# Single-core transformer block in raw engine code: layer norm, strided causal attention and top-1 expert MLP, with routing lists built on chip and a software-pipelined main loop

A Trainium2 kernel in raw Bass, reviewed for correctness before it was run.

## The reference

~~~python
import numpy as np
import jax
import jax.numpy as jnp
def _softmax(x, axis=-1):
    return jax.nn.softmax(x, axis=axis)
def _gelu(x):
    return jax.nn.gelu(x, approximate=True)
def _silu(x):
    return jax.nn.silu(x)
def _sigmoid(x):
    return jax.nn.sigmoid(x)
def _layernorm(x, axis=-1, eps=1e-05):
    m = jnp.mean(x, axis=axis, keepdims=True)
    v = jnp.var(x, axis=axis, keepdims=True)
    return (x - m) / jnp.sqrt(v + eps)
def _scatter_add(tgt, idx, src, axis=0):
    return tgt.at[idx].add(src)
def _segment_sum(src, seg, n):
    return jax.ops.segment_sum(src, seg, n)
kernel_name = 'mk_prb_d1_jaxref_r4_53ed4b'
def setup_inputs(seed: int=0):
    np.random.seed(seed)
    _w = jnp.asarray
    def _L0_attn_setup():
        import jax, jax.numpy as jnp
        import numpy as np
        W_SEG = 512
        R = 4
        OFFSET = 0
        H = 16
        C = 256
        M = W_SEG // R
        def _mha(xi, w_in, b_in, w_out, b_out):
            b, s, m, c = xi.shape
            dh = c // H
            qkv = jnp.einsum('bsmc,ec->bsme', xi, w_in) + b_in
            q, k, v = jnp.split(qkv, 3, axis=-1)
            q = q.reshape(b, s, m, H, dh)
            k = k.reshape(b, s, m, H, dh)
            v = v.reshape(b, s, m, H, dh)
            scores = jnp.einsum('bsqhd,bskhd->bshqk', q, k) / jnp.sqrt(jnp.asarray(dh, xi.dtype))
            causal = jnp.tril(jnp.ones((m, m), dtype=bool))
            scores = jnp.where(causal, scores, jnp.asarray(-1000000000.0, xi.dtype))
            p = jax.nn.softmax(scores, axis=-1)
            o = jnp.einsum('bshqk,bskhd->bsqhd', p, v).reshape(b, s, m, c)
            return jnp.einsum('bsmc,oc->bsmo', o, w_out) + b_out
        key = jax.random.key(seed)
        k1, k2, k3, k4, k5 = jax.random.split(key, 5)
        x = jax.random.normal(k1, (4, 2048, C), dtype=jnp.float32)
        w_in = jax.random.normal(k2, (3 * C, C), dtype=jnp.float32) * C ** (-0.5)
        b_in = jnp.zeros((3 * C,), dtype=jnp.float32)
        w_out = jax.random.normal(k3, (C, C), dtype=jnp.float32) * C ** (-0.5)
        b_out = jnp.zeros((C,), dtype=jnp.float32)
        return {'x': x, 'w_in': w_in, 'b_in': b_in, 'w_out': w_out, 'b_out': b_out}
    _L0_attn_in = _L0_attn_setup()
    def _L0_ffn_setup():
        import jax, jax.numpy as jnp
        import numpy as np
        B, K, D = (128, 32, 256)
        E = 32
        H = int(D * 0.25)
        def _rsqrt_uniform(key, shape, d):
            bound = d ** (-0.5)
            return jax.random.uniform(key, shape, jnp.float32, -bound, bound)
        key = jax.random.key(seed)
        ks = jax.random.split(key, 7)
        return {'x': jax.random.normal(ks[0], (B, K, D), jnp.float32), 'router_w': _rsqrt_uniform(ks[1], (E, D), D), 'router_b': _rsqrt_uniform(ks[2], (E,), D), 'weights1': _rsqrt_uniform(ks[3], (E, D, H), H), 'bias1': _rsqrt_uniform(ks[4], (E, H), H), 'weights2': _rsqrt_uniform(ks[5], (E, H, D), D), 'bias2': _rsqrt_uniform(ks[6], (E, D), D)}
    _L0_ffn_in = _L0_ffn_setup()
    _d = {'L0_attn_x': _L0_attn_in['x'], 'L0_attn_w_in': _L0_attn_in['w_in'], 'L0_attn_b_in': _L0_attn_in['b_in'], 'L0_attn_w_out': _L0_attn_in['w_out'], 'L0_attn_b_out': _L0_attn_in['b_out'], 'L0_ffn_router_w': _L0_ffn_in['router_w'], 'L0_ffn_router_b': _L0_ffn_in['router_b'], 'L0_ffn_weights1': _L0_ffn_in['weights1'], 'L0_ffn_bias1': _L0_ffn_in['bias1'], 'L0_ffn_weights2': _L0_ffn_in['weights2'], 'L0_ffn_bias2': _L0_ffn_in['bias2']}
    _x0 = _d['L0_attn_x']
    _d['L0_attn_x'] = jax.random.normal(jax.random.fold_in(jax.random.key(seed), 1), (4, 2048, 256), dtype=_x0.dtype)
    del _x0
    return _d
def reference(L0_attn_x, L0_attn_w_in, L0_attn_b_in, L0_attn_w_out, L0_attn_b_out, L0_ffn_router_w, L0_ffn_router_b, L0_ffn_weights1, L0_ffn_bias1, L0_ffn_weights2, L0_ffn_bias2):
    def _L0_attn_ref(x, w_in, b_in, w_out, b_out):
        import jax, jax.numpy as jnp
        import numpy as np
        W_SEG = 512
        R = 4
        OFFSET = 0
        H = 16
        C = 256
        M = W_SEG // R
        def _mha(xi, w_in, b_in, w_out, b_out):
            b, s, m, c = xi.shape
            dh = c // H
            qkv = jnp.einsum('bsmc,ec->bsme', xi, w_in) + b_in
            q, k, v = jnp.split(qkv, 3, axis=-1)
            q = q.reshape(b, s, m, H, dh)
            k = k.reshape(b, s, m, H, dh)
            v = v.reshape(b, s, m, H, dh)
            scores = jnp.einsum('bsqhd,bskhd->bshqk', q, k) / jnp.sqrt(jnp.asarray(dh, xi.dtype))
            causal = jnp.tril(jnp.ones((m, m), dtype=bool))
            scores = jnp.where(causal, scores, jnp.asarray(-1000000000.0, xi.dtype))
            p = jax.nn.softmax(scores, axis=-1)
            o = jnp.einsum('bshqk,bskhd->bsqhd', p, v).reshape(b, s, m, c)
            return jnp.einsum('bsmc,oc->bsmo', o, w_out) + b_out
        b, n, c = x.shape
        s = n // W_SEG
        xr = x.reshape(b, s, W_SEG, c)
        xi = xr[:, :, OFFSET::R, :]
        oi = _mha(xi, w_in, b_in, w_out, b_out)
        out = jnp.zeros_like(xr).at[:, :, OFFSET::R, :].set(oi)
        return out.reshape(b, n, c)
    def _L0_ffn_ref(x, router_w, router_b, weights1, bias1, weights2, bias2):
        import jax, jax.numpy as jnp
        import numpy as np
        B, K, D = (128, 32, 256)
        E = 32
        H = int(D * 0.25)
        def _rsqrt_uniform(key, shape, d):
            bound = d ** (-0.5)
            return jax.random.uniform(key, shape, jnp.float32, -bound, bound)
        b, k, d = x.shape
        x_flat = x.reshape(-1, d)
        n = x_flat.shape[0]
        logits = x_flat @ router_w.T + router_b
        routed_idx = jnp.argmax(logits, axis=-1)
        def expert_mlp(w1, b1, w2, b2):
            h = jax.nn.relu(x_flat @ w1 + b1)
            return jax.nn.relu(h @ w2 + b2)
        y_all = jax.vmap(expert_mlp)(weights1, bias1, weights2, bias2)
        out_flat = y_all[routed_idx, jnp.arange(n)]
        return out_flat.reshape(b, k, d)
    x = L0_attn_x
    xn = _layernorm(x, axis=-1)
    x = x + _L0_attn_ref(xn, L0_attn_w_in, L0_attn_b_in, L0_attn_w_out, L0_attn_b_out) + _L0_ffn_ref(xn, L0_ffn_router_w, L0_ffn_router_b, L0_ffn_weights1, L0_ffn_bias1, L0_ffn_weights2, L0_ffn_bias2)
    return x
_drawn_inputs = setup_inputs
def setup_inputs(seed=0):
    import zlib
    import numpy as np
    out = dict(_drawn_inputs(seed))
    spreads = {'L0_attn_b_in': (0.0, 0.1), 'L0_attn_b_out': (0.0, 0.1)}
    factors = {'L0_ffn_bias1': 5.807}
    for name, (base, spread) in spreads.items():
        noise = np.random.default_rng([zlib.crc32(name.encode()), seed]).standard_normal(out[name].shape)
        drawn = base * np.exp(spread * noise) if base else spread * noise
        out[name] = jnp.asarray(drawn.astype(out[name].dtype))
    for name, factor in factors.items():
        out[name] = (out[name] * factor).astype(out[name].dtype)
    return out
~~~

## The kernel

A first version; none has passed the check yet.

The kernel normalises all 8192 tokens, routes each to one of 32 experts, and builds on chip a list of 96 expert-pure tiles of 128 token slots. A 16-trip main loop then gathers, normalises, runs the MLP on and scatters three pairs of tiles per trip. The attention of one 128-row segment per trip is interleaved with this, its last stages running one trip late. Attention results are kept in SBUF and added onto every fourth output row by one accumulating DMA at the end. All ordering uses monotonic semaphores whose wait values are computed from the loop register.

~~~python
from contextlib import ExitStack
import concourse.bass as bass
from concourse import mybir
FP32 = mybir.dt.float32
BF16 = mybir.dt.bfloat16
I32 = mybir.dt.int32
ALU = mybir.AluOpType
ACT = mybir.ActivationFunctionType
AX = mybir.AxisListType
P = 128
D = 256
C = D // P
R = 4
NSEG = 16
NTOK = NSEG * P * R
NH = 16
DH = D // NH
E = 32
HID = D // 4
T = NTOK // P
SLOTS = 3
NPAIR = NSEG * SLOTS
NTILE = 2 * NPAIR
NIDX = NTILE + 2 * SLOTS
U1 = 4
BANKS = 4
SETUP = 23
NEG = -1e9
FAR = 1048576.0
EPS = 1e-5
assert NTILE >= T + E - 1
def head_of(j, n):
    return 8 * (n // 2) + 2 * j + n % 2
def build(nc, x, consts, w_in, b_qk, b_v, w_out, b_out, r_w, r_b, w1, b1, w2, b2, out):
    ctx = ExitStack()
    with ctx:
        def sb(name, shape, dt=FP32):
            return ctx.enter_context(nc.sbuf_tensor(name, shape, dt))
        def sem(name):
            return ctx.enter_context(nc.semaphore(name))
        ident = sb("ident", [P, P])
        identb = sb("identb", [P, P], BF16)
        causal = sb("causal", [P, P], BF16)
        before = sb("before", [P, P], BF16)
        onesb = sb("onesb", [P, P], BF16)
        zeros = sb("zeros", [P, NTILE], BF16)
        iota_i = sb("iota_i", [P, P], I32)
        iota = sb("iota", [P, P])
        part_i = sb("part_i", [P, 1], I32)
        part = sb("part", [P, 1])
        rank_i = sb("rank_i", [P, E], I32)
        rank = sb("rank", [P, E])
        tok_i = sb("tok_i", [P, T], I32)
        tok1 = sb("tok1", [P, T])
        halves = sb("halves", [P, 5])
        eps = sb("eps", [P, 4])
        power = sb("power", [P, 4])
        w_in_s = sb("w_in_s", [P, C, 3 * D])
        b_qk_s = sb("b_qk_s", [P, 2 * C])
        q_bias = sb("q_bias", [P, C])
        k_bias = sb("k_bias", [P, C, 2])
        b_v_s = sb("b_v_s", [P, D])
        w_out_s = sb("w_out_s", [P, C, D])
        b_out_s = sb("b_out_s", [P, D])
        r_w_s = sb("r_w_s", [P, C, E])
        r_b_s = sb("r_b_s", [P, E])
        w1_s = sb("w1_s", [P, C, E * HID])
        w2_s = sb("w2_s", [HID + 1, E * D])
        b1_rep = sb("b1_rep", [3 * E, HID])
        b1_hi = sb("b1_hi", [3 * E, HID], BF16)
        b1_rest = sb("b1_rest", [3 * E, HID])
        b1_mid = sb("b1_mid", [3 * E, HID], BF16)
        b1_low = sb("b1_low", [3 * E, HID])
        b1_sum = sb("b1_sum", [3 * E, HID])
        b1_part = sb("b1_part", [3 * E, HID], BF16)
        b1_s = sb("b1_s", [P, E * HID], BF16)
        xin = sb("xin", [P, U1, R, D])
        st1 = sb("st1", [P, R, 6])
        mv1 = sb("mv1", [P, U1, R, 2])
        sd1 = sb("sd1", [P, U1, R])
        rs1 = sb("rs1", [P, U1, R])
        xn1 = sb("xn1", [P, 2, R, D])
        xT1 = sb("xT1", [P, 2, C, R, P])
        xTa = sb("xTa", [P, NSEG, C, P])
        lg = sb("lg", [P, R, E])
        lmax = sb("lmax", [P, R])
        hit = sb("hit", [P, R, E])
        first = sb("first", [P, R])
        onehot = sb("onehot", [P, E, T])
        count = sb("count", [P, E, T])
        place = sb("place", [P, E, T])
        ends = sb("ends", [P, E + 1])
        rowtot = sb("rowtot", [P, E], BF16)
        cnt_i = sb("cnt_i", [P, E], I32)
        til_i = sb("til_i", [P, E], I32)
        til = sb("til", [P, E])
        cum = sb("cum", [P, E])
        offs = sb("offs", [P, E])
        base0 = sb("base0", [P, E])
        base = sb("base", [P, E])
        past = sb("past", [P, E])
        te0 = sb("te0", [P, 1])
        te1 = sb("te1", [P, 1])
        te_i = sb("te_i", [1, P], I32)
        pos = sb("pos", [P, T])
        pos_i = sb("pos_i", [P, T], I32)
        tile_i = sb("tile_i", [P, T], I32)
        slot_i = sb("slot_i", [P, T], I32)
        tile_f = sb("tile_f", [P, T])
        slot_f = sb("slot_f", [P, T])
        at_slot = sb("at_slot", [P, 2, 4, P])
        slot_col = sb("slot_col", [P, 2, 4])
        tok_at = sb("tok_at", [P, 2, 4, NTILE])
        empty = sb("empty", [P, NTILE])
        sfar = sb("sfar", [P, NTILE])
        gidx = sb("gidx", [P, NIDX], I32)
        sidx = sb("sidx", [P, NTILE], I32)
        gcol = sb("gcol", [P, SLOTS, 2], I32)
        scol = sb("scol", [P, SLOTS, 2], I32)
        xg = sb("xg", [P, SLOTS, 2, D])
        st2 = sb("st2", [P, 2, 6])
        mv2 = sb("mv2", [P, SLOTS, 2, 2])
        sd2 = sb("sd2", [P, SLOTS, 2])
        rs2 = sb("rs2", [P, SLOTS, 2])
        xn2 = sb("xn2", [P, SLOTS, 2, D])
        xT2 = sb("xT2", [P, C, 2, P])
        hid = sb("hid", [P, 2, HID])
        hT = sb("hT", [HID + 1, 2, P])
        yb = sb("yb", [P, SLOTS, 2, D])
        xa = sb("xa", [P, C, P])
        qT = sb("qT", [P, C, P])
        kT = sb("kT", [P, C, 2, P])
        v = sb("v", [P, NH, DH + 1])
        nmax = sb("nmax", [P, NH])
        rsum = sb("rsum", [P, NH])
        on = sb("on", [P, NH, DH])
        oT = sb("oT", [P, C, P])
        att = sb("att", [P, NSEG + 1, D])
        probs = count[:, :, :].rearrange("p e t -> p (e t)").rearrange("p (n k) -> p n k", k=P)
        probsT = place[:, :, :].rearrange("p e t -> p (e t)").rearrange("p (n k) -> p n k", k=P)
        bank = [ctx.enter_context(nc.psum_tensor(f"bank{i}", [P, 512], FP32)) for i in range(8)]
        b_att, b_xT, b_h, b_y = bank[4], bank[5], bank[6], bank[7]
        x_seg = x.rearrange("b (s p r) c -> (b s) p (r c)", p=P, r=R)
        out_rows = out.rearrange("b n c -> (b n) c")
        x_rows = x.rearrange("b n c -> (b n) c")
        att_rows = out.rearrange("b (s p r) c -> p (b s) r c", p=P, r=R)[:, :, 0, :]
        passed_dve = sem("passed_dve")
        passed_pe = sem("passed_pe")
        passed_pool = sem("passed_pool")
        pool_set = sem("pool_set")
        const_in = sem("const_in")
        w_attn_in = sem("w_attn_in")
        w_rout_in = sem("w_rout_in")
        w_exp_in = sem("w_exp_in")
        b1_in = sem("b1_in")
        b1_split = sem("b1_split")
        b1_laid = sem("b1_laid")
        bias_made = sem("bias_made")
        x_in = [sem(f"x_in{u}") for u in range(U1)]
        st1_done = sem("st1_done")
        mv1_done = sem("mv1_done")
        sd1_done = sem("sd1_done")
        rs1_done = sem("rs1_done")
        xn1_done = sem("xn1_done")
        tr1_done = sem("tr1_done")
        xT1_done = sem("xT1_done")
        xTa_done = sem("xTa_done")
        lg_psum = sem("lg_psum")
        lg_done = sem("lg_done")
        rt_step = sem("rt_step")
        oh_done = sem("oh_done")
        dsp = sem("dsp")
        tot_ready = sem("tot_ready")
        tot_psum = sem("tot_psum")
        te_ready = sem("te_ready")
        te_psum = sem("te_psum")
        te_done = sem("te_done")
        pos_done = sem("pos_done")
        slot_oh = sem("slot_oh")
        slot_set = sem("slot_set")
        tok_done = sem("tok_done")
        list_mm = sem("list_mm")
        idx_done = sem("idx_done")
        gcol_set = sem("gcol_set")
        scol_set = sem("scol_set")
        gathered = [sem(f"gathered{s}") for s in range(SLOTS)]
        scattered = [sem(f"scattered{s}") for s in range(SLOTS)]
        st2_done = sem("st2_done")
        mv2_done = sem("mv2_done")
        sd2_done = sem("sd2_done")
        rs2_done = sem("rs2_done")
        xn2_done = sem("xn2_done")
        tr2_done = sem("tr2_done")
        xT2_done = sem("xT2_done")
        h_psum = sem("h_psum")
        h_done = sem("h_done")
        hT_psum = sem("hT_psum")
        hT_done = sem("hT_done")
        y_psum = sem("y_psum")
        y_done = sem("y_done")
        att_set = sem("att_set")
        xa_in = sem("xa_in")
        v_psum = sem("v_psum")
        v_done = sem("v_done")
        qk_psum = sem("qk_psum")
        qk_done = sem("qk_done")
        s_psum = sem("s_psum")
        max_done = sem("max_done")
        exp_done = sem("exp_done")
        pt_psum = sem("pt_psum")
        pt_even = sem("pt_even")
        pt_odd = sem("pt_odd")
        o_psum = sem("o_psum")
        rs_done = sem("rs_done")
        on_done = sem("on_done")
        oT_psum = sem("oT_psum")
        oT_done = sem("oT_done")
        r_psum = sem("r_psum")
        att_done = sem("att_done")
        added = sem("added")
        block = ctx.enter_context(nc.Block())
        @block.sync
        def _(sp):
            def load_x(k, u):
                sp.dma_start(xin[:, u, :, :].rearrange("p r c -> p (r c)"), x_seg[k]).then_inc(x_in[u], 16)
            load_x(0, 0)
            sp.dma_start(r_w_s[:, :, :], r_w).then_inc(w_rout_in, 16)
            sp.dma_start(r_b_s[:, :], r_b.rearrange("(a e) -> a e", a=1).broadcast_to([P, E])).then_inc(w_rout_in, 16)
            sp.dma_start(halves[:, :], consts).then_inc(const_in, 16)
            for u in range(1, U1):
                load_x(u, u)
            sp.dma_start(b_qk_s[:, :], b_qk).then_inc(const_in, 16)
            for n in range(3):
                sp.dma_start(b1_rep[n * E:(n + 1) * E, :], b1).then_inc(b1_in, 16)
            sp.dma_start(w_in_s[:, :, :], w_in).then_inc(w_attn_in, 16)
            sp.dma_start(w_out_s[:, :, :], w_out).then_inc(w_attn_in, 16)
            sp.dma_start(b_v_s[:, :], b_v.rearrange("(a n) -> a n", a=1).broadcast_to([P, D])).then_inc(w_attn_in, 16)
            sp.dma_start(b_out_s[:, :], b_out.rearrange("(a n) -> a n", a=1).broadcast_to([P, D])).then_inc(w_attn_in, 16)
            with sp.Fori(0, NSEG // U1 - 1) as i:
                for u in range(U1):
                    sp.wait_ge(xn1_done, i * U1 + u + 1)
                    sp.dma_start(xin[:, u, :, :].rearrange("p r c -> p (r c)"),
                                 x_seg[bass.ds(i * U1 + u + U1, 1)].rearrange("a p n -> (a p) n")).then_inc(x_in[u], 16)
            sp.wait_ge(b1_split, 9)
            sp.wait_ge(pool_set, SETUP)
            for n in range(3):
                sp.dma_start(b1_s[n:n + 1, :].rearrange("a (e h) -> a e h", e=E),
                             b1_part[n * E:(n + 1) * E, :]).then_inc(b1_laid, 16)
            sp.dma_start(w1_s[:, :, :], w1).then_inc(w_exp_in, 16)
            sp.dma_start(w2_s[0:HID, :], w2).then_inc(w_exp_in, 16)
            sp.dma_start(w2_s[HID:HID + 1, :], b2.rearrange("(a e) n -> a (e n)", a=1)).then_inc(w_exp_in, 16)
            sp.wait_ge(xTa_done, NSEG)
            with sp.Fori(0, NSEG) as i:
                sp.wait_ge(v_psum, i)
                sp.wait_ge(qk_psum, i)
                sp.dma_start(xa[:, :, :].rearrange("p c n -> p (c n)"),
                             xTa[:, bass.ds(i, 1), :, :].rearrange("p a c n -> p (a c n)")).then_inc(xa_in, 16)
        @block.gpsimd
        def _(pool):
            done = [0]
            def step(ins):
                done[0] += 1
                ins.then_inc(pool_set, 1)
            splits = [0]
            def split(ins):
                splits[0] += 1
                ins.then_inc(b1_split, 1)
                pool.wait_ge(b1_split, splits[0])
            step(pool.memset(eps[:, :], EPS))
            step(pool.memset(power[:, :], -0.5))
            step(pool.memset(ident[:, :], 0.0))
            pool.wait_ge(pool_set, 3)
            step(pool.affine_select(out=ident[:, :], in_=ident[:, :], compare_op=ALU.not_equal, fill=1.0,
                                    base=0, pattern=[[-1, P]], channel_multiplier=1))
            step(pool.iota(rank_i[:, :], [[-1, E]], base=E, channel_multiplier=0))
            pool.wait_ge(pool_set, 5)
            step(pool.tensor_copy(rank[:, :], rank_i[:, :]))
            def others():
                step(pool.memset(causal[:, :], 0.0))
                step(pool.memset(before[:, :], 1.0))
                step(pool.memset(onesb[:, :], 1.0))
                step(pool.memset(zeros[:, :], 0.0))
                step(pool.iota(iota_i[:, :], [[1, P]], base=0, channel_multiplier=0))
                step(pool.iota(part_i[:, :], [[0, 1]], base=0, channel_multiplier=1))
                step(pool.iota(tok_i[:, :].rearrange("p (s r) -> p s r", r=R), [[P * R, NSEG], [1, R]], base=1,
                               channel_multiplier=R))
                step(pool.memset(b1_s[:, :], 0.0))
                step(pool.memset(gidx[:, NTILE:NIDX], 0.0))
                step(pool.memset(ends[:, 0:1], 0.0))
                step(pool.memset(v[:, :, :], 1.0))
                pool.wait_ge(pool_set, done[0])
                step(pool.tensor_copy(identb[:, :], ident[:, :]))
                step(pool.affine_select(out=causal[:, :], in_=causal[:, :], compare_op=ALU.is_ge, fill=NEG,
                                        base=0, pattern=[[-1, P]], channel_multiplier=1))
                step(pool.affine_select(out=before[:, :], in_=before[:, :], compare_op=ALU.is_gt, fill=0.0,
                                        base=0, pattern=[[1, P]], channel_multiplier=-1))
                step(pool.tensor_copy(iota[:, :], iota_i[:, :]))
                step(pool.tensor_copy(part[:, :], part_i[:, :]))
                step(pool.tensor_copy(tok1[:, :], tok_i[:, :]))
                pool.wait_ge(b1_in, 48)
                pool.wait_ge(const_in, 32)
                split(pool.tensor_copy(b1_hi[:, :], b1_rep[:, :]))
                split(pool.tensor_tensor(b1_rest[:, :], b1_rep[:, :], b1_hi[:, :], ALU.subtract))
                split(pool.tensor_copy(b1_mid[:, :], b1_rest[:, :]))
                split(pool.tensor_tensor(b1_low[:, :], b1_rest[:, :], b1_mid[:, :], ALU.subtract))
                split(pool.tensor_scalar(b1_sum[:, :], b1_hi[:, :], halves[0:3 * E, 2:3], None, ALU.mult))
                split(pool.tensor_scalar(b1_rest[:, :], b1_mid[:, :], halves[0:3 * E, 3:4], None, ALU.mult))
                split(pool.tensor_tensor(b1_sum[:, :], b1_sum[:, :], b1_rest[:, :], ALU.add))
                split(pool.tensor_scalar(b1_low[:, :], b1_low[:, :], halves[0:3 * E, 4:5], None, ALU.mult))
                split(pool.tensor_tensor(b1_part[:, :], b1_sum[:, :], b1_low[:, :], ALU.add))
            others()
            assert done[0] == SETUP
            with pool.Fori(0, NSEG // U1) as i:
                for u in range(U1):
                    k = i * U1 + u
                    pool.wait_ge(mv1_done, k + 1)
                    pool.tensor_tensor(sd1[:, u, :], mv1[:, u, :, 1], eps[:, :], ALU.add).then_inc(sd1_done, 1)
                    pool.wait_ge(sd1_done, k + 1)
                    pool.tensor_tensor(rs1[:, u, :], sd1[:, u, :], power[:, :], ALU.pow).then_inc(rs1_done, 1)
                    pool.wait_ge(rs1_done, k + 1)
                    pool.wait_ge(tr1_done, k - 1 if u else k)
                    pool.sem_inc(passed_pool, 1)
                    for r in range(R):
                        last = pool.tensor_scalar(xn1[:, u % 2, r, :], xin[:, u, r, :], mv1[:, u, r, 0:1],
                                                  rs1[:, u, r:r + 1], ALU.subtract, ALU.mult)
                    last.then_inc(xn1_done, 1)
            pool.wait_ge(pos_done, 1)
            with pool.Fori(0, T // 8) as i:
                for u in range(2):
                    n = i * 2 + u
                    pool.wait_ge(list_mm, n)
                    pool.tensor_copy(slot_col[:, u, :], slot_f[:, bass.ds(n * 4, 4)]).then_inc(slot_set, 1)
                    pool.wait_ge(slot_set, n + 1)
                    pool.sem_inc(passed_pool, 1)
                    for m in range(4):
                        last = pool.tensor_scalar(at_slot[:, u, m, :], iota[:, :], slot_col[:, u, m:m + 1], None,
                                                  ALU.is_equal)
                    last.then_inc(slot_oh, 1)
            def gather(s, n):
                for t in range(2):
                    pool.indirect_dma_start(out=xg[:, s, t, :], out_offset=None, in_=x_rows[:, :],
                                            in_offset=bass.IndirectOffsetOnAxis(ap=gcol[:, s, t:t + 1], axis=0))\
                        .then_inc(gathered[s], 16)
            pool.wait_ge(idx_done, 1)
            for s in range(SLOTS):
                pool.tensor_copy(gcol[:, s, :], gidx[:, 2 * s:2 * s + 2]).then_inc(gcol_set, 1)
            pool.wait_ge(gcol_set, SLOTS)
            for s in range(SLOTS):
                gather(s, s)
            pool.wait_ge(mv2_done, 1)
            pool.tensor_tensor(sd2[:, 0, :], mv2[:, 0, :, 1], eps[:, 0:2], ALU.add).then_inc(sd2_done, 1)
            pool.wait_ge(sd2_done, 1)
            pool.tensor_tensor(rs2[:, 0, :], sd2[:, 0, :], power[:, 0:2], ALU.pow).then_inc(rs2_done, 1)
            with pool.Fori(0, NSEG) as i:
                for s in range(SLOTS):
                    n = i * SLOTS + s
                    s1 = (s + 1) % SLOTS
                    pool.wait_ge(mv2_done, n + 2)
                    pool.tensor_tensor(sd2[:, s1, :], mv2[:, s1, :, 1], eps[:, 0:2], ALU.add).then_inc(sd2_done, 1)
                    pool.wait_ge(sd2_done, n + 2)
                    pool.tensor_tensor(rs2[:, s1, :], sd2[:, s1, :], power[:, 0:2], ALU.pow).then_inc(rs2_done, 1)
                    pool.wait_ge(scattered[s], i * 32)
                    pool.tensor_copy(scol[:, s, :], sidx[:, bass.ds(n * 2, 2)]).then_inc(scol_set, 1)
                    pool.wait_ge(gathered[s], i * 32 + 32)
                    pool.tensor_copy(gcol[:, s, :], gidx[:, bass.ds(n * 2 + 2 * SLOTS, 2)]).then_inc(gcol_set, 1)
                    pool.wait_ge(scol_set, n + 1)
                    pool.wait_ge(gcol_set, n + 1 + SLOTS)
                    pool.wait_ge(y_done, n + 1)
                    pool.sem_inc(passed_pool, 1)
                    for t in range(2):
                        pool.indirect_dma_start(out=out_rows[:, :],
                                                out_offset=bass.IndirectOffsetOnAxis(ap=scol[:, s, t:t + 1], axis=0),
                                                in_=yb[:, s, t, :], in_offset=None, bounds_check=NTOK - 1,
                                                oob_is_err=False).then_inc(scattered[s], 16)
                    gather(s, n)
            for s in range(SLOTS):
                pool.wait_ge(scattered[s], 32 * NSEG)
                pool.wait_ge(gathered[s], 32 * NSEG + 32)
            pool.wait_ge(att_done, NSEG + 1)
            pool.dma_start(att_rows, att[:, 1:NSEG + 1, :], accum_op=ALU.add).then_inc(added, 16)
            pool.wait_ge(added, 16)
        @block.vector
        def _(dve):
            dve.wait_ge(pool_set, 6)
            dve.wait_ge(w_rout_in, 32)
            with dve.Fori(0, NSEG // U1) as i:
                for u in range(U1):
                    k = i * U1 + u
                    dve.wait_ge(x_in[u], i * 16 + 16)
                    for r in range(R):
                        last = dve.bn_stats(st1[:, r, :], xin[:, u, r, :])
                    last.then_inc(st1_done, 1)
                    dve.wait_ge(st1_done, k + 1)
                    dve.sem_inc(passed_dve, 1)
                    for r in range(R):
                        last = dve.bn_aggr(mv1[:, u, r, :], st1[:, r, :])
                    last.then_inc(mv1_done, 1)
                    dve.wait_ge(lg_psum, k + 1)
                    dve.tensor_tensor(lg[:, :, :], bank[4][:, 0:R * E].rearrange("p (r e) -> p r e", r=R),
                                      r_b_s[:, None, :].broadcast_to([P, R, E]), ALU.add).then_inc(lg_done, 1)
                    dve.wait_ge(lg_done, k + 1)
                    dve.reduce_max(lmax[:, :], lg[:, :, :], AX.X).then_inc(rt_step, 1)
                    dve.wait_ge(rt_step, k * 4 + 1)
                    dve.tensor_tensor(hit[:, :, :], lg[:, :, :], lmax[:, :, None].broadcast_to([P, R, E]),
                                      ALU.is_equal).then_inc(rt_step, 1)
                    dve.wait_ge(rt_step, k * 4 + 2)
                    dve.tensor_tensor(hit[:, :, :], hit[:, :, :], rank[:, None, :].broadcast_to([P, R, E]),
                                      ALU.mult).then_inc(rt_step, 1)
                    dve.wait_ge(rt_step, k * 4 + 3)
                    dve.reduce_max(first[:, :], hit[:, :, :], AX.X).then_inc(rt_step, 1)
                    dve.wait_ge(rt_step, k * 4 + 4)
                    dve.tensor_tensor(onehot[:, :, bass.ds(k * R, R)].rearrange("p e r -> p r e"),
                                      rank[:, None, :].broadcast_to([P, R, E]),
                                      first[:, :, None].broadcast_to([P, R, E]), ALU.is_equal).then_inc(oh_done, 1)
            steps = [0]
            def step(ins):
                steps[0] += 1
                ins.then_inc(dsp, 1)
                dve.wait_ge(dsp, steps[0])
            dve.wait_ge(pool_set, SETUP)
            dve.wait_ge(oh_done, NSEG)
            oh_flat = onehot[:, :, :].rearrange("p e t -> p (e t)")
            step(dve.tensor_tensor_scan(count[:, :, :].rearrange("p e t -> p (e t)"), oh_flat, oh_flat, 0.0,
                                        ALU.add, ALU.max))
            step(dve.tensor_copy(ends[:, 1:E + 1], count[:, :, T - 1]))
            dve.tensor_tensor(rowtot[:, :], ends[:, 1:E + 1], ends[:, 0:E], ALU.subtract).then_inc(tot_ready, 1)
            dve.wait_ge(tot_psum, 1)
            step(dve.tensor_scalar(cnt_i[:, :], bank[0][:, E:2 * E], float(P - 1), None, ALU.add))
            step(dve.tensor_scalar(til_i[:, :], cnt_i[:, :], 7, None, ALU.arith_shift_right))
            step(dve.tensor_copy(til[:, :], til_i[:, :]))
            step(dve.tensor_tensor_scan(cum[:, :], til[:, :], til[:, :], 0.0, ALU.add, ALU.max))
            step(dve.tensor_scalar(past[:, :], cum[:, :], part[:, 0:1], None, ALU.is_le))
            step(dve.reduce_sum(te0[:, :], past[:, :], AX.X))
            dve.tensor_scalar(te1[:, :], te0[:, :], float(E - 1), None, ALU.min).then_inc(te_ready, 1)
            step(dve.tensor_tensor(offs[:, :], cum[:, :], til[:, :], ALU.subtract))
            step(dve.scalar_tensor_tensor(base0[:, :], offs[:, :], float(P), bank[0][:, 0:E], ALU.mult, ALU.add))
            step(dve.scalar_tensor_tensor(base[:, :], base0[:, :], -1.0, ends[:, 0:E], ALU.add, ALU.subtract))
            step(dve.tensor_tensor(place[:, :, :], count[:, :, :], base[:, :, None].broadcast_to([P, E, T]), ALU.add))
            step(dve.tensor_tensor(place[:, :, :], place[:, :, :], onehot[:, :, :], ALU.mult))
            step(dve.reduce_sum(pos[:, :], place[:, :, :].rearrange("p e t -> p t e"), AX.X))
            step(dve.tensor_copy(pos_i[:, :], pos[:, :]))
            dve.tensor_scalar(slot_i[:, :], pos_i[:, :], P - 1, None, ALU.bitwise_and)
            step(dve.tensor_scalar(tile_i[:, :], pos_i[:, :], 7, None, ALU.arith_shift_right))
            dve.tensor_copy(slot_f[:, :], slot_i[:, :]).then_inc(pos_done, 1)
            step(dve.tensor_copy(tile_f[:, :], tile_i[:, :]))
            dve.wait_ge(te_psum, 1)
            dve.tensor_copy(te_i[0:1, :], bank[1][0:1, 0:P]).then_inc(te_done, 1)
            with dve.Fori(0, T // 8) as i:
                for u in range(2):
                    n = i * 2 + u
                    dve.wait_ge(list_mm, n)
                    for m in range(4):
                        last = dve.tensor_scalar(tok_at[:, u, m, :], iota[:, 0:NTILE],
                                                 tile_f[:, bass.ds(n * 4 + m, 1)], tok1[:, bass.ds(n * 4 + m, 1)],
                                                 ALU.is_equal, ALU.mult)
                    last.then_inc(tok_done, 1)
            dve.wait_ge(list_mm, T // 4 + 2)
            dve.tensor_scalar(gidx[:, 0:NTILE], bank[2][:, 0:NTILE], -1.0, 0.0, ALU.add, ALU.max)
            step(dve.tensor_scalar(empty[:, :], bank[2][:, 0:NTILE], 0.0, FAR, ALU.is_equal, ALU.mult))
            dve.scalar_tensor_tensor(sidx[:, :], bank[2][:, 0:NTILE], -1.0, empty[:, :], ALU.add, ALU.add)\
                .then_inc(idx_done, 1)
            dve.memset(hT[HID:HID + 1, :, :], 1.0)
            dve.memset(probsT[:, :, :], 1.0).then_inc(att_set, 1)
            def stats(s, n, turn):
                dve.wait_ge(gathered[s], turn * 32 + 32)
                for t in range(2):
                    last = dve.bn_stats(st2[:, t, :], xg[:, s, t, :])
                last.then_inc(st2_done, 1)
                dve.wait_ge(st2_done, n + 1)
                dve.sem_inc(passed_dve, 1)
                for t in range(2):
                    last = dve.bn_aggr(mv2[:, s, t, :], st2[:, t, :])
                last.then_inc(mv2_done, 1)
            def normalise(s, n):
                dve.wait_ge(rs2_done, n + 1)
                for t in range(2):
                    last = dve.tensor_scalar(xn2[:, s, t, :], xg[:, s, t, :], mv2[:, s, t, 0:1], rs2[:, s, t:t + 1],
                                             ALU.subtract, ALU.mult)
                last.then_inc(xn2_done, 1)
            def relu_hidden(n):
                dve.wait_ge(h_psum, n + 1)
                dve.tensor_scalar(hid[:, :, :], b_h[:, 0:2 * HID].rearrange("p (t h) -> p t h", t=2), 0.0, None,
                                  ALU.max).then_inc(h_done, 1)
            def sums(s, n, i):
                dve.wait_ge(y_psum, n + 1)
                dve.wait_ge(scattered[s], i * 32)
                dve.scalar_tensor_tensor(yb[:, s, :, :].rearrange("p t c -> p (t c)"), b_y[:, :], 0.0,
                                         xg[:, s, :, :].rearrange("p t c -> p (t c)"), ALU.max, ALU.add)\
                    .then_inc(y_done, 1)
            def turn_probs(j, i):
                dve.wait_ge(pt_psum, i * BANKS + j + 1)
                dve.tensor_copy(probsT[:, 4 * j:4 * j + 4, :].rearrange("p n k -> p (n k)"), bank[j][:, :])\
                    .then_inc(pt_even, 1)
            def norm_out(i):
                dve.wait_ge(o_psum, i + 1)
                o = b_att[:, 0:NH * (DH + 1)].rearrange("p (h d) -> p h d", h=NH)
                dve.reciprocal(rsum[:, :], o[:, :, DH]).then_inc(rs_done, 1)
                dve.wait_ge(rs_done, i + 1)
                dve.tensor_tensor(on[:, :, :], o[:, :, 0:DH], rsum[:, :, None].broadcast_to([P, NH, DH]), ALU.mult)\
                    .then_inc(on_done, 1)
            def bias_out(i):
                dve.wait_ge(r_psum, i + 1)
                dve.tensor_tensor(att[:, bass.ds(i, 1), :].rearrange("p a c -> p (a c)"), b_att[:, 0:D],
                                  b_out_s[:, :], ALU.add).then_inc(att_done, 1)
            stats(0, 0, 0)
            normalise(0, 0)
            dve.wait_ge(w_attn_in, 64)
            with dve.Fori(0, NSEG) as i:
                n = i * SLOTS
                stats(1, n + 1, i)
                relu_hidden(n)
                norm_out(i)
                normalise(1, n + 1)
                sums(0, n, i)
                bias_out(i)
                stats(2, n + 2, i)
                dve.wait_ge(v_psum, i + 1)
                dve.tensor_tensor(v[:, :, 0:DH], b_att[:, 0:D].rearrange("p (h d) -> p h d", h=NH),
                                  b_v_s[:, :].rearrange("p (h d) -> p h d", h=NH), ALU.add).then_inc(v_done, 1)
                relu_hidden(n + 1)
                normalise(2, n + 2)
                sums(1, n + 1, i)
                for j in range(BANKS):
                    dve.wait_ge(s_psum, i * BANKS + j + 1)
                    dve.tensor_reduce(nmax[:, 4 * j:4 * j + 4], bank[j][:, :].rearrange("p (n k) -> p n k", n=4),
                                      AX.X, ALU.max, negate=True).then_inc(max_done, 1)
                stats(0, n + 3, i + 1)
                relu_hidden(n + 2)
                turn_probs(0, i)
                normalise(0, n + 3)
                sums(2, n + 2, i)
                turn_probs(2, i)
            norm_out(NSEG)
            bias_out(NSEG)
        @block.scalar
        def _(act):
            with act.Fori(0, NSEG // U1) as i:
                for u in range(U1):
                    k = i * U1 + u
                    act.wait_ge(tr1_done, k + 1)
                    for c in range(C):
                        last = act.activation(xT1[:, u % 2, c, :, :].rearrange("p r n -> p (r n)"),
                                              bank[2 * (u % 2) + c][:, :], ACT.Copy)
                    last.then_inc(xT1_done, 1)
                    act.wait_ge(xT1_done, k + 1)
                    act.activation(xTa[:, bass.ds(k, 1), :, :].rearrange("p a c n -> p (a c) n"),
                                   xT1[:, u % 2, :, 0, :], ACT.Copy).then_inc(xTa_done, 1)
            act.wait_ge(const_in, 32)
            for c in range(C):
                act.activation(q_bias[:, c:c + 1], b_qk_s[:, c:c + 1], ACT.Copy, scale=DH ** -0.5)
                for m in range(2):
                    last = act.activation(k_bias[:, c, m:m + 1], b_qk_s[:, C + c:C + c + 1], ACT.Copy,
                                          scale=halves[:, m:m + 1])
            last.then_inc(bias_made, 1)
            def turn_probs(j, i):
                act.wait_ge(pt_psum, i * BANKS + j + 1)
                act.activation(probsT[:, 4 * j:4 * j + 4, :].rearrange("p n k -> p (n k)"), bank[j][:, :], ACT.Copy)\
                    .then_inc(pt_odd, 1)
            def turn_x(n):
                act.wait_ge(tr2_done, n + 1)
                act.activation(xT2[:, :, :, :].rearrange("p c t n -> p (c t n)"), b_xT[:, :], ACT.Copy)\
                    .then_inc(xT2_done, 1)
            def turn_hidden(n):
                act.wait_ge(hT_psum, n + 1)
                act.activation(hT[0:HID, :, :].rearrange("p t n -> p (t n)"), b_h[0:HID, P:P + 2 * P], ACT.Copy)\
                    .then_inc(hT_done, 1)
            def turn_out(i):
                act.wait_ge(oT_psum, i + 1)
                act.activation(oT[:, :, :].rearrange("p c n -> p (c n)"), b_att[:, 0:D], ACT.Copy).then_inc(oT_done, 1)
            def exps(j, i):
                act.wait_ge(max_done, i * BANKS + j + 1)
                for m in range(4):
                    last = act.activation(probs[:, 4 * j + m, :], bank[j][:, m * P:(m + 1) * P], ACT.Exp,
                                          bias=nmax[:, 4 * j + m:4 * j + m + 1])
                last.then_inc(exp_done, 1)
            act.wait_ge(bias_made, 1)
            act.wait_ge(idx_done, 1)
            with act.Fori(0, NSEG) as i:
                n = i * SLOTS
                turn_x(n)
                turn_hidden(n)
                turn_out(i)
                turn_x(n + 1)
                act.wait_ge(qk_psum, i + 1)
                for c in range(C):
                    act.activation(qT[:, c, :], b_att[:, c * P:(c + 1) * P], ACT.Identity, scale=DH ** -0.5,
                                   bias=q_bias[:, c:c + 1])
                    for m in range(2):
                        last = act.activation(kT[:, c, m, :], b_att[:, (C + c) * P:(C + c + 1) * P], ACT.Identity,
                                              scale=halves[:, m:m + 1], bias=k_bias[:, c, m:m + 1])
                last.then_inc(qk_done, 1)
                turn_hidden(n + 1)
                exps(0, i)
                turn_x(n + 2)
                exps(1, i)
                turn_hidden(n + 2)
                exps(2, i)
                turn_probs(1, i)
                exps(3, i)
                turn_probs(3, i)
            turn_out(NSEG)
        @block.tensor
        def _(pe):
            pe.wait_ge(pool_set, 6)
            pe.wait_ge(w_rout_in, 32)
            with pe.Fori(0, NSEG // U1) as i:
                for u in range(U1):
                    k = i * U1 + u
                    pe.wait_ge(xn1_done, k + 1)
                    for c in range(C):
                        for r in range(R):
                            last = pe.transpose(bank[2 * (u % 2) + c][:, r * P:(r + 1) * P],
                                                xn1[:, u % 2, r, c * P:(c + 1) * P], ident[:, :])
                    last.then_inc(tr1_done, 1)
                    pe.wait_ge(xT1_done, k + 1)
                    pe.wait_ge(lg_done, k)
                    for r in range(R):
                        for c in range(C):
                            last = pe.matmul(bank[4][:, r * E:(r + 1) * E], xT1[:, u % 2, c, r, :],
                                             r_w_s[:, c, :], start=(c == 0), stop=(c == C - 1))
                    last.then_inc(lg_psum, 1)
            pe.wait_ge(tot_ready, 1)
            pe.wait_ge(pool_set, SETUP)
            pe.matmul(bank[0][:, 0:E], before[:, :], rowtot[:, :], start=True, stop=True)
            pe.matmul(bank[0][:, E:2 * E], onesb[:, :], rowtot[:, :], start=True, stop=True).then_inc(tot_psum, 1)
            pe.wait_ge(te_ready, 1)
            pe.matmul(bank[1][0:1, 0:P], te1[:, 0:1], ident[:, :], start=True, stop=True).then_inc(te_psum, 1)
            pe.matmul(bank[2][:, 0:NTILE], onesb[:, :], zeros[:, :], start=True, stop=False).then_inc(list_mm, 1)
            with pe.Fori(0, T // 8) as i:
                for u in range(2):
                    n = i * 2 + u
                    pe.wait_ge(slot_oh, n + 1)
                    pe.wait_ge(tok_done, n + 1)
                    for m in range(4):
                        last = pe.matmul(bank[2][:, 0:NTILE], at_slot[:, u, m, :], tok_at[:, u, m, :],
                                         start=False, stop=False)
                    last.then_inc(list_mm, 1)
            pe.matmul(bank[2][:, 0:NTILE], onesb[:, :], zeros[:, :], start=False, stop=True).then_inc(list_mm, 1)
            def turn_x(s, n):
                pe.wait_ge(xn2_done, n + 1)
                pe.wait_ge(xT2_done, n)
                for c in range(C):
                    for t in range(2):
                        last = pe.transpose(b_xT[:, (2 * c + t) * P:(2 * c + t + 1) * P],
                                            xn2[:, s, t, c * P:(c + 1) * P], ident[:, :])
                last.then_inc(tr2_done, 1)
            def hidden(n, experts):
                pe.wait_ge(xT2_done, n + 1)
                pe.wait_ge(hT_done, n)
                for t in range(2):
                    o = b_h[:, t * HID:(t + 1) * HID]
                    at = bass.ds(experts[t] * HID, HID)
                    pe.matmul(o, onesb[:, :], b1_s[:, at], start=True, stop=False)
                    for c in range(C):
                        last = pe.matmul(o, xT2[:, c, t, :], w1_s[:, c, at], start=False, stop=(c == C - 1))
                last.then_inc(h_psum, 1)
            def turn_hidden(n):
                pe.wait_ge(h_done, n + 1)
                pe.sem_inc(passed_pe, 1)
                for t in range(2):
                    last = pe.transpose(b_h[0:HID, (1 + t) * P:(2 + t) * P], hid[:, t, :], ident[:, :])
                last.then_inc(hT_psum, 1)
            def outputs(n, experts):
                pe.wait_ge(hT_done, n + 1)
                pe.wait_ge(y_done, n)
                for t in range(2):
                    last = pe.matmul(b_y[:, t * D:(t + 1) * D], hT[:, t, :], w2_s[:, bass.ds(experts[t] * D, D)],
                                     start=True, stop=True)
                last.then_inc(y_psum, 1)
            def attend(i):
                pe.wait_ge(pt_even, i * 2)
                pe.wait_ge(pt_odd, i * 2)
                pe.wait_ge(v_done, i)
                pe.wait_ge(qk_done, i)
                for j in range(BANKS):
                    for m in range(4):
                        h = head_of(j, m)
                        last = pe.matmul(b_att[:, h * (DH + 1):(h + 1) * (DH + 1)], probsT[:, 4 * j + m, :],
                                         v[:, h, :], start=True, stop=True)
                last.then_inc(o_psum, 1)
            def turn_out(i):
                pe.wait_ge(on_done, i + 1)
                flat = on[:, :, :].rearrange("p h d -> p (h d)")
                for c in range(C):
                    last = pe.transpose(b_att[:, c * P:(c + 1) * P], flat[:, c * P:(c + 1) * P], ident[:, :])
                last.then_inc(oT_psum, 1)
            def project(i):
                pe.wait_ge(oT_done, i + 1)
                for c in range(C):
                    last = pe.matmul(b_att[:, 0:D], oT[:, c, :], w_out_s[:, c, :], start=(c == 0), stop=(c == C - 1))
                last.then_inc(r_psum, 1)
            def values(i):
                pe.wait_ge(xa_in, i * 16 + 16)
                pe.wait_ge(att_done, i + 1)
                for c in range(C):
                    last = pe.matmul(b_att[:, 0:D], xa[:, c, :], w_in_s[:, c, 2 * D:3 * D], start=(c == 0),
                                     stop=(c == C - 1))
                last.then_inc(v_psum, 1)
            def queries_keys(i):
                pe.wait_ge(v_done, i + 1)
                for g in range(2 * C):
                    for c in range(C):
                        last = pe.matmul(b_att[:, g * P:(g + 1) * P], w_in_s[:, c, g * P:(g + 1) * P], xa[:, c, :],
                                         start=(c == 0), stop=(c == C - 1))
                last.then_inc(qk_psum, 1)
            def scores(i):
                pe.wait_ge(qk_done, i + 1)
                pe.wait_ge(pt_even, i * 2)
                pe.wait_ge(pt_odd, i * 2)
                for j in range(BANKS):
                    for m in range(4):
                        pe.matmul(bank[j][:, m * P:(m + 1) * P], identb[:, :], causal[:, :], start=(m == 0),
                                  stop=False, skip_group_check=True)
                for g in range(C):
                    for j in range(BANKS):
                        rows = slice(32 * j, 32 * j + 32)
                        last = pe.matmul(bank[j][:, g * 2 * P:(g + 1) * 2 * P], qT[rows, g, :],
                                         kT[rows, g, :, :].rearrange("p m n -> p (m n)"), start=False,
                                         stop=(g == C - 1), skip_group_check=True)
                        if g == C - 1:
                            last.then_inc(s_psum, 1)
            def turn_probs(j, i):
                pe.wait_ge(exp_done, i * BANKS + j + 1)
                for m in range(4):
                    last = pe.transpose(bank[j][:, m * P:(m + 1) * P], probs[:, 4 * j + m, :], ident[:, :])
                last.then_inc(pt_psum, 1)
            pe.wait_ge(te_done, 1)
            pe.wait_ge(idx_done, 1)
            pe.wait_ge(att_set, 1)
            pe.wait_ge(b1_laid, 48)
            pe.wait_ge(w_exp_in, 48)
            pe.wait_ge(w_attn_in, 64)
            with pe.Fori(0, NSEG) as i:
                n = i * SLOTS
                experts = [pe.value_load(te_i[0:1, bass.ds(i * 2 * SLOTS + m, 1)], min_val=0, max_val=E - 1)
                           for m in range(2 * SLOTS)]
                turn_x(0, n)
                attend(i)
                hidden(n, experts[0:2])
                turn_hidden(n)
                turn_out(i)
                outputs(n, experts[0:2])
                project(i)
                turn_x(1, n + 1)
                values(i)
                hidden(n + 1, experts[2:4])
                queries_keys(i)
                turn_hidden(n + 1)
                outputs(n + 1, experts[2:4])
                scores(i)
                turn_x(2, n + 2)
                hidden(n + 2, experts[4:6])
                turn_probs(0, i)
                turn_hidden(n + 2)
                turn_probs(1, i)
                outputs(n + 2, experts[4:6])
                turn_probs(2, i)
                turn_probs(3, i)
            attend(NSEG)
            turn_out(NSEG)
            project(NSEG)
def kernel(L0_attn_x, L0_attn_w_in, L0_attn_b_in, L0_attn_w_out, L0_attn_b_out, L0_ffn_router_w, L0_ffn_router_b,
           L0_ffn_weights1, L0_ffn_bias1, L0_ffn_weights2, L0_ffn_bias2):
    import concourse.bacc as bacc
    import numpy as np
    from concourse.bass_utils import run_bass_kernel_spmd
    def rows(a):
        a = np.asarray(a)
        return np.ascontiguousarray(a.reshape(C, P, a.shape[1]).transpose(1, 0, 2))
    b_in = np.asarray(L0_attn_b_in)
    w1 = np.asarray(L0_ffn_weights1).reshape(E, C, P, HID).transpose(2, 1, 0, 3)
    w2 = np.asarray(L0_ffn_weights2).transpose(1, 0, 2)
    row = np.arange(P)
    consts = np.stack([row // DH % 2 == 0, row // DH % 2 == 1] + [row // E == n for n in range(3)], axis=1)
    arrays = {
        "x": np.asarray(L0_attn_x),
        "consts": consts.astype(np.float32),
        "w_in": rows(np.asarray(L0_attn_w_in).T),
        "b_qk": np.ascontiguousarray(b_in[:2 * D].reshape(2 * C, P).T),
        "b_v": np.ascontiguousarray(b_in[2 * D:]),
        "w_out": rows(np.asarray(L0_attn_w_out).T),
        "b_out": np.asarray(L0_attn_b_out),
        "r_w": rows(np.asarray(L0_ffn_router_w).T),
        "r_b": np.asarray(L0_ffn_router_b),
        "w1": np.ascontiguousarray(w1).reshape(P, C, E * HID),
        "b1": np.asarray(L0_ffn_bias1),
        "w2": np.ascontiguousarray(w2).reshape(HID, E * D),
        "b2": np.asarray(L0_ffn_bias2),
    }
    nc = bacc.Bacc("TRN2", target_bir_lowering=False, num_devices=1)
    args = [nc.dram_tensor(f"in_{name}", a.shape, mybir.dt.from_np(a.dtype), kind="ExternalInput").ap()
            for name, a in arrays.items()]
    out = nc.dram_tensor("out", arrays["x"].shape, FP32, kind="ExternalOutput").ap()
    build(nc, *args, out)
    r = run_bass_kernel_spmd(nc, [{f"in_{name}": a for name, a in arrays.items()}], core_ids=[0])
    return r.results[0]["out"]
~~~

## The check

The check is the build for the chip, then a run in the instruction-level simulator with its race detector on. The run must end, and the outputs must be finite and agree with the reference within bounds. The ways it can end:

A. it passes
B. a data race: two accesses to the same memory (SBUF, PSUM or DRAM) that nothing orders, a PSUM bank conflict among them
C. a semaphore race: a wait that different increments can meet, or an increment or clear that is not ordered with a wait and can change what the wait sees
D. deadlock or hang: instructions wait on each other for ever, whether the build finds the cycle, the simulator stops, or the run times out
E. NaN or inf turns up in an output or on the way
F. wrong values: finite, but they differ from the reference by more than the check allows
G. a read of memory that was never written or still holds another tile's data, or an access out of bounds
H. the build refuses the kernel: no space, an operand or instruction that the hardware rules do not allow, or a check of the builder such as low-precision accumulation
I. the chip stops the program with an error

## The review, before the run

**Space.** The SBUF tensors sum to about 198 KiB per partition. The Trainium skill's SBUF page puts about 208 KiB within reach, and `probs`/`probsT` reuse `count`/`place`. The eight PSUM tensors take one bank each, and 81 semaphores are declared.

**Setup counts.** There are 6 early and 17 later pool steps, which equals `SETUP = 23`. The bias split makes 9 increments, matching `wait_ge(b1_split, 9)`. The DMA totals 32, 48, 64 and 48 match the loads issued.

**First phase.** `xn1` is double-buffered. `k - 1 if u else k` covers the transposes of trip k-2. The refill of `xin[:, u]` waits on `xn1_done`, which follows both the statistics and the normalisation reads. PE reuses banks 0–3 only after `xT1_done` and bank 4 only after `lg_done`.

**Routing.**
- The flat scan minus `ends[e]`, plus `offs*128` and the count from lower partitions, minus 1, gives a zero-based place.
- At most 95 tiles are needed, and `NTILE` is 96.
- `list_mm` is 1 after the zeroing matmul and n+2 after group n. So `wait_ge(list_mm, n)` frees the buffers of group n-2, and the final wait of 18 is reached.
- Empty slots give index 1048575, which `bounds_check=NTOK - 1` drops. Prefetch past the last tile reads `gidx` columns 96–101, which are set to zero.

**Main loop, deadlock.**
- Pool produces `rs2_done` n+2 before it blocks on `y_done` n+1.
- DVE needs that value for `normalise(1, n+1)`, which precedes `sums(0, n, i)`. The same order holds for the other two slots.
- `stats(0, n + 3, i + 1)` needs the gather issued at slot 0 of the same trip, which `sums(0, …)` has already released.
- The last trip needs `gathered[0]` = 544 = 17·32, which is reached.
- PE, ACT and DVE orders agree through `turn_probs`. The drain reaches `att_done` 17.

**PSUM.**
- Bank 4 passes through attend, transpose, project, values and q/k. Each handoff is closed by `on_done`, `oT_done`, `att_done`, `v_done` or `qk_done`.
- In bank 6, `hidden` waits for `hT_done` n and `turn_hidden` for `h_done` n+1.
- In banks 0–3, each bank goes from maximum to exponential to transpose to copy. `pt_even` and `pt_odd` at 2i gate the next scores.
- Each scores bank is started once, on its first mask matmul. The PSUM page of the Trainium skill says a start clears the bits of the whole bank, so the other mask columns overwrite and the q·k products add.

**SBUF reuse.** `yb` is guarded by `scattered[s]` ≥ 32i. `xg` is guarded by `y_done`, `gcol` by `gathered`, and `xa` by `qk_psum`. `xT2`, `hT`, `qT`, `kT`, `oT` and `v` are rewritten only after a PE increment that follows their last PE reader.

**Semaphore sharing.** The two gathers of a slot share one semaphore, but every wait needs both. The next pair is issued only after the previous total was observed. No partial count can satisfy a wait.

**Initial data.** `probsT` and `v` start at one, so trip 0 gives finite values in `att[:, 0]`, which is never stored. `hT` row 64, `w2_s` row 64 and the zero rows of `b1_s` are all set before PE reads them.

**Layouts and numerics.** `head_of(j, n)` matches row block 32j and the masked halves of `kT`. The three-way bf16 bias split keeps fp32 accuracy. Counts and list entries are exact integers. A near-tie in routing would change one token's expert; with gaps around 0.2 and fp32 error near 1e-6, this is a few percent over 8192 tokens.

**Builder rules.** Three forms carry some risk:
- the `b1_s` DMA, shaped [1,32,64] against [32,64];
- the register-addressed scalar columns `tile_f[:, bass.ds(n * 4 + m, 1)]` on DVE;
- the scores groups, closed by `stop` only on half of each bank under `skip_group_check=True`.

**Least trust.** Not all of the scatters into `out_rows[:, :]` are ordered against each other. Their live rows are disjoint because each token has exactly one place, so an address-level detector sees no overlap. A detector that charges each scatter with the whole tensor would report a race. The final accumulate does wait for all of them with `scattered[s], 32 * NSEG`.

Chances: A 0.58, B 0.12, C 0.03, D 0.03, E 0.01, F 0.09, G 0.02, H 0.11, I 0.01.

Forecast: A

## The result

The version passed the check.

## Why

The pass is the only run shown, so the reasons below come from the code. Runs with a line left out are "not run".

**Pool and DVE order in the main loop.** In DVE code, `normalise(1, n + 1)` stands before `sums(0, n, i)`. The first needs `rs2_done` n+2 and the second produces `y_done` n+1. In Pool code, the `ALU.pow` that makes `rs2_done` n+2 stands before `pool.wait_ge(y_done, n + 1)`, so Pool delivers before it blocks. Had that `ALU.pow` stood after the `y_done` wait, DVE would stop in `normalise` and Pool at `y_done`, each holding what the other needs.

**Gather counts.** Two DMAs share `gathered[s]`. Pool issues the next pair only after `pool.wait_ge(gathered[s], i * 32 + 32)`, and DVE waits for `turn * 32 + 32`. A total therefore means both DMAs of that pair. The prologue plus 16 trips gives 17·32 = 544, which is the final wait. A wait for half a pair could have been met by a mixture of both DMAs.

**Output rows.** Each token has one place, so the live scatter rows are disjoint. Empty slots get 0 − 1 + 1048576 = 1048575, which `bounds_check=NTOK - 1` drops. The accumulating DMA follows `pool.wait_ge(scattered[s], 32 * NSEG)` for every slot and `att_done` 17. Without the scatter waits and the `gathered[s]` waits beside them it could read rows that the last scatters had yet to write.

**PSUM groups in one bank.** By the clearing rule the review cites, a second start in a bank wipes the written-bits of an open group in the same 32-partition quadrants. `hidden` closes tile 0 before it starts tile 1, because `for t in range(2):` is the outer loop. `queries_keys` and the router logits use the same nesting. With both bias matmuls issued before the products, on a chip tile 0's first `w1_s` product would overwrite its bias instead of adding to it.

The token list uses one start, on the zeroing matmul, and every later matmul into bank 2 has `start=False` until the list is read. In `scores`, bank j starts once at `m == 0` and receives q·k products only from row block 32j.

**List buffers.** `list_mm` counts 1 + 16 + 1 = 18, which is `T // 4 + 2`. A wait for n at group n means group n−2 is finished, so two buffers suffice. A wait for n−1 would allow overwriting operands of a running matmul.

**Attention handoffs.** `attend(i)` uses the previous segment's probabilities, gated by `pt_even` and `pt_odd` at 2i and `v_done` at i. PE rewrites bank 4 for `values(i)` only after `att_done` i+1. The result of segment k lands in `att[:, k + 1]`, and `att[:, 1:NSEG + 1, :]` is what is added.

`v` starts at one and DVE rewrites only `v[:, :, 0:DH]`, so column `DH` keeps producing the softmax denominator. An unwritten `v` would have been read in trip 0, a read of memory that was never written.

**Routing.** `rank` falls with the expert number, so the maximum of `hit` picks the first of equal logits, as argmax does. At most 64 + 31 = 95 tiles are needed, and `NTILE` is 96.

**Not settled.** The margin of the numerical agreement is not shown, nor how close any routing tie came. The pass does not say whether the detector compared scatter rows or accepted the scatters for another reason. Nothing waits on `passed_dve`, `passed_pe` or `passed_pool`; whether the build or the detector needs those increments is not run.

## On a chip

The pass leaves open the chip's accuracy for the Pool `ALU.pow`, the fp32 matmul rounding behind a near-tied route, and the dropping of repeated out-of-range scatter indices; nothing shown covers these. The final accumulate should be safe against the scatters, because the Trainium skill's DMA page asks for a wait on the earlier DMA's semaphore and the code waits for all of them.

## The review in hindsight

The forecast was right. The deciding step was to set Pool and DVE side by side in code order: "Pool produces `rs2_done` n+2 before it blocks on `y_done` n+1." Together with the semaphore totals (544 for the gathers, 18 for the list, 17 for `att_done`), these were the review's main grounds against a hang.

The scatter worry was also worked to its end. The rows are disjoint by construction, and the doubt left was a detector that charges whole tensors. The three forms were named and accepted by the check.

There is one real gap. The PSUM clearing rule was applied only to `scores`. `hidden` also places two accumulating groups in one bank with a start each, and `queries_keys` and the router logits place four each. They are safe because each group closes before the next starts, and the loop nesting shows this. The review's bank 6 line covered only the semaphores. The token list, with one start over sixteen batches of four accumulating matmuls, was likewise counted for semaphores but not for written-bits.

## What to carry to other kernels

In a pipelined loop over several engines, put the streams side by side and check that each engine issues what the others need before it reaches its own blocking wait. Where groups share a PSUM bank and a 32-partition quadrant, read the loop nesting as well as the semaphores: check that a group issues its last matmul before the next start there, or that only the first group starts and the later groups write columns of their own. Where two DMAs share a semaphore, check that the next pair is issued only after the full previous total was seen and that every wait is for a full total, and let an accumulating DMA wait for every earlier writer of its rows.
